# Earlier q/k projection, separate q and k arrival semaphores, and a reordered prologue and softmax-shift schedule in the four-engine attention pipeline

A Trainium2 kernel in raw Bass, reviewed for correctness before it was run.

## The reference

~~~python
import numpy as np
import jax
import jax.numpy as jnp
def _softmax(x, axis=-1):
    return jax.nn.softmax(x, axis=axis)
def _gelu(x):
    return jax.nn.gelu(x, approximate=True)
def _silu(x):
    return jax.nn.silu(x)
def _sigmoid(x):
    return jax.nn.sigmoid(x)
def _layernorm(x, axis=-1, eps=1e-05):
    m = jnp.mean(x, axis=axis, keepdims=True)
    v = jnp.var(x, axis=axis, keepdims=True)
    return (x - m) / jnp.sqrt(v + eps)
def _scatter_add(tgt, idx, src, axis=0):
    return tgt.at[idx].add(src)
def _segment_sum(src, seg, n):
    return jax.ops.segment_sum(src, seg, n)
kernel_name = 'mk_conv_seq_d1_conv_nchw512_r2_c1aab3'
def setup_inputs(seed: int=0):
    np.random.seed(seed)
    _w = jnp.asarray
    def _rec_inputs():
        import jax
        import jax.numpy as jnp
        _gk = jax.random.key(seed)
        x = 7.22e-05 + 1 * jax.random.normal(jax.random.fold_in(_gk, 1), (4, 256, 32, 32), jnp.float32)
        return x
    x = _rec_inputs()
    def _L0_conv_setup():
        import jax, jax.numpy as jnp
        import numpy as np
        C = 256
        CQK = C // 8
        key = jax.random.key(seed)
        ks = jax.random.split(key, 7)
        s = 0.02
        x = jax.random.normal(ks[0], (4, C, 32, 32), dtype=jnp.float32)
        Wq = jax.random.normal(ks[1], (CQK, C), dtype=jnp.float32) * s
        bq = jnp.zeros((CQK,), dtype=jnp.float32)
        Wk = jax.random.normal(ks[2], (CQK, C), dtype=jnp.float32) * s
        bk = jnp.zeros((CQK,), dtype=jnp.float32)
        Wv = jax.random.normal(ks[3], (C, C), dtype=jnp.float32) * s
        bv = jnp.zeros((C,), dtype=jnp.float32)
        return {'x': x, 'Wq': Wq, 'bq': bq, 'Wk': Wk, 'bk': bk, 'Wv': Wv, 'bv': bv}
    _L0_conv_all = _L0_conv_setup()
    _L0_conv_in = {k: v for k, v in _L0_conv_all.items() if k in ('Wq', 'bq', 'Wk', 'bk', 'Wv', 'bv')}
    del _L0_conv_all
    return {'x': x, 'L0_conv_Wq': _L0_conv_in['Wq'], 'L0_conv_bq': _L0_conv_in['bq'], 'L0_conv_Wk': _L0_conv_in['Wk'], 'L0_conv_bk': _L0_conv_in['bk'], 'L0_conv_Wv': _L0_conv_in['Wv'], 'L0_conv_bv': _L0_conv_in['bv']}
def reference(x, L0_conv_Wq, L0_conv_bq, L0_conv_Wk, L0_conv_bk, L0_conv_Wv, L0_conv_bv):
    import jax
    import jax.numpy as jnp
    def _L0_conv_ref(x, Wq, bq, Wk, bk, Wv, bv):
        import jax, jax.numpy as jnp
        import numpy as np
        C = 256
        CQK = C // 8
        B, Cc, W, H = x.shape
        N = W * H
        xf = x.reshape(B, Cc, N)
        q = jnp.einsum('oc,bcn->bon', Wq, xf) + bq[None, :, None]
        k = jnp.einsum('oc,bcn->bon', Wk, xf) + bk[None, :, None]
        v = jnp.einsum('oc,bcn->bon', Wv, xf) + bv[None, :, None]
        scores = jnp.einsum('bqi,bqj->bij', q, k)
        attn = jax.nn.softmax(scores, axis=-1)
        out = jnp.einsum('bcj,bij->bci', v, attn)
        return out.reshape(B, Cc, W, H) + x
    def _gn(v, G=32, eps=1e-05):
        B_, C_, H_, W_ = v.shape
        g = v.reshape(B_, G, C_ // G, H_, W_)
        m = jnp.mean(g, axis=(2, 3, 4), keepdims=True)
        s = jnp.var(g, axis=(2, 3, 4), keepdims=True)
        return ((g - m) / jnp.sqrt(s + eps)).reshape(v.shape)
    def _ln_c(v, eps=1e-06):
        m = jnp.mean(v, axis=1, keepdims=True)
        s = jnp.var(v, axis=1, keepdims=True)
        return (v - m) / jnp.sqrt(s + eps)
    def _ln_t(v, eps=1e-05):
        m = jnp.mean(v, axis=-1, keepdims=True)
        s = jnp.var(v, axis=-1, keepdims=True)
        return (v - m) / jnp.sqrt(s + eps)
    def _to_tokens(v):
        B_, C_, H_, W_ = v.shape
        return v.reshape(B_, C_, H_ * W_).transpose(0, 2, 1)
    def _from_tokens(t, like):
        B_, C_, H_, W_ = like.shape
        return t.transpose(0, 2, 1).reshape(B_, C_, H_, W_)
    x = _L0_conv_ref(x, L0_conv_Wq, L0_conv_bq, L0_conv_Wk, L0_conv_bk, L0_conv_Wv, L0_conv_bv)
    return x
_drawn_inputs = setup_inputs
def setup_inputs(seed=0):
    import zlib
    import numpy as np
    out = dict(_drawn_inputs(seed))
    spreads = {'L0_conv_bq': (0.0, 0.8), 'L0_conv_bk': (0.0, 0.8), 'L0_conv_bv': (0.0, 0.1)}
    factors = {'L0_conv_Wq': 4.268, 'L0_conv_Wk': 4.042, 'L0_conv_Wv': 3.241}
    for name, (base, spread) in spreads.items():
        noise = np.random.default_rng([zlib.crc32(name.encode()), seed]).standard_normal(out[name].shape)
        drawn = base * np.exp(spread * noise) if base else spread * noise
        out[name] = jnp.asarray(drawn.astype(out[name].dtype))
    for name, factor in factors.items():
        out[name] = (out[name] * factor).astype(out[name].dtype)
    return out
~~~

## The kernel before

This version passed the check below.

~~~python
from contextlib import ExitStack
import concourse.bass as bass
from concourse import mybir
def nonlocal_attention(nc, x, wqk_t, bias_qk, wv_t, bv, out):
    fp32 = mybir.dt.float32
    fp32r = mybir.dt.float32r
    ALU = mybir.AluOpType
    ACT = mybir.ActivationFunctionType
    AX = mybir.AxisListType
    P = 128
    BATCH, C, N = x.shape
    CQK = C // 8
    CT = C // P
    HALF = N // 2
    JT = N // P
    TH = JT // 2
    PER = 2 * JT
    RING = 4
    AHEAD = 2
    SHIFT = 3 * CQK
    K_A = SHIFT
    K_B = SHIFT + 2
    DMA = 16
    HI, LO = 0, 1
    S, QK, V, ROW = "scores", "project q, k", "project v", "shifts to rows"
    FRONT = {0: (S, 6, 0), 1: (S, 7, 0), 3: (QK, 0, 1), 4: (QK, 1, 1),
             7: (S, 0, 1), 8: (S, 1, 1), 9: (S, 2, 1), 10: (S, 3, 1), 11: (V, 0, 1),
             12: (S, 4, 1), 14: (S, 5, 1), 15: (V, 1, 1)}
    SLOT = {item[:2]: n % 2 for n, item in enumerate(FRONT.values())}
    ROWS = {5: (ROW, 1, 0), 13: (ROW, 0, 1)}
    x_v = x.rearrange("b (t p) n -> b p t n", p=P)
    out_v = out.rearrange("b (t p) n -> b p t n", p=P)
    ctx = ExitStack()
    with ctx:
        def sb(name, shape, dt=fp32):
            return ctx.enter_context(nc.sbuf_tensor(name, shape, dt))
        def sem(name):
            return ctx.enter_context(nc.semaphore(name))
        x_sb = sb("x_sb", [P, BATCH, CT, N])
        x_hi = sb("x_hi", [P, CT, N], fp32r)
        x_lo = sb("x_lo", [P, CT, N], fp32r)
        wqk = sb("wqk", [P, CT, P])
        wqk_hi = sb("wqk_hi", [P, CT, P], fp32r)
        wqk_lo = sb("wqk_lo", [P, CT, P], fp32r)
        wv = sb("wv", [P, CT, C])
        wv_hi = sb("wv_hi", [P, CT, C], fp32r)
        wv_lo = sb("wv_lo", [P, CT, C], fp32r)
        bias = sb("bias", [P, 1])
        lo_rows = sb("lo_rows", [P, 1])
        lo_bias = sb("lo_bias", [P, 1])
        bv_sb = sb("bv_sb", [P, CT])
        eye = sb("eye", [P, P])
        eye_r = sb("eye_r", [P, P], fp32r)
        ones = sb("ones", [P, N])
        qk_cut = sb("qk_cut", [P, N], fp32r)
        qk_parts = sb("qk_parts", [P, N], fp32r)
        q_a = sb("q_a", [P, N], fp32r)
        k_a = sb("k_a", [P, N], fp32r)
        q_b = sb("q_b", [P, N], fp32r)
        k_b = sb("k_b", [P, N], fp32r)
        v_hi = sb("v_hi", [P, JT, C], fp32r)
        v_lo = sb("v_lo", [P, JT, C], fp32r)
        dump = sb("dump", [P, 2, N])
        negmax = sb("negmax", [P, JT])
        rowsum = sb("rowsum", [P, JT])
        logsum = sb("logsum", [P, JT])
        shift = sb("shift", [P, JT])
        shift_parts = sb("shift_parts", [P, JT, 2], fp32r)
        w_full = sb("w_full", [P, RING, HALF])
        w_hi = sb("w_hi", [P, RING, HALF], fp32r)
        w_lo = sb("w_lo", [P, RING, HALF], fp32r)
        o_sb = sb("o_sb", [P, 2, CT, HALF])
        acc = ctx.enter_context(nc.psum_tensor("acc", [P, CT, HALF], fp32))
        st = ctx.enter_context(nc.psum_tensor("st", [P, 2, HALF], fp32))
        slot = [ctx.enter_context(nc.psum_tensor(f"slot{i}", [P, N], fp32)) for i in range(2)]
        x0_in = [sem("x0_in0"), sem("x0_in1")]
        x_in = sem("x_in")
        wqk_in = sem("wqk_in")
        wv_in = sem("wv_in")
        small_in = sem("small_in")
        consts = sem("consts")
        eye_made = sem("eye_made")
        wcut = sem("wcut")
        wsplit = sem("wsplit")
        x_cut = sem("x_cut")
        x_split = sem("x_split")
        qk_ready = sem("qk_ready")
        qk_cut_done = sem("qk_cut_done")
        qk_split = sem("qk_split")
        a_in = [sem("a_in0"), sem("a_in1")]
        qb_in = [sem("qb_in0"), sem("qb_in1")]
        kb_in = [sem("kb_in0"), sem("kb_in1")]
        scores_ready = sem("scores_ready")
        negmax_ready = sem("negmax_ready")
        rowsum_ready = sem("rowsum_ready")
        logsum_ready = sem("logsum_ready")
        shift_full = sem("shift_full")
        shift_cut = sem("shift_cut")
        shift_ready = sem("shift_ready")
        row_ready = sem("row_ready")
        row_put = sem("row_put")
        v_ready = sem("v_ready")
        v_cut = sem("v_cut")
        v_split = sem("v_split")
        st_ready = sem("st_ready")
        exp_done = sem("exp_done")
        w_cut = sem("w_cut")
        w_split = sem("w_split")
        av_done = sem("av_done")
        acc_read = sem("acc_read")
        out_sent = [sem("out_sent0"), sem("out_sent1")]
        sp_passed = sem("sp_passed")
        pool_passed = sem("pool_passed")
        act_passed = sem("act_passed")
        PRE = RING
        def cols(h):
            return slice(h * HALF, (h + 1) * HALF)
        def front(s, more):
            what, k, image = (FRONT | ROWS).get(s, (None, 0, 0))
            return (what, k, image) if image == 0 or more else (None, 0, 0)
        def place(s, b):
            return b + s // PER, s % PER // JT, s % JT
        def v_home(b, g):
            if b is None:
                return (acc, st)[g][:, :, :].rearrange("p i n -> p (i n)")
            return slot[SLOT[V, g]][:, :]
        block = ctx.enter_context(nc.Block())
        @block.sync
        def _(sp):
            for h in range(2):
                sp.sem_inc(out_sent[h], 1)
            sp.dma_start(wqk[:, :, :], wqk_t.rearrange("(t p) m -> p t m", p=P)).then_inc(wqk_in, DMA)
            for h in range(2):
                sp.dma_start(x_sb[:, 0, :, cols(h)], x_v[0, :, :, cols(h)]).then_inc(x0_in[h], DMA)
            sp.dma_start(wv[:, :, :], wv_t.rearrange("(t p) m -> p t m", p=P)).then_inc(wv_in, DMA)
            def stack(dst, row, src_row, n, h, done):
                sp.dma_start(dst[row * CQK:(row + n) * CQK, cols(h)].bitcast(fp32),
                             qk_parts[src_row * CQK:(src_row + n) * CQK, cols(h)].bitcast(fp32)).then_inc(done, DMA)
            def q_stack(dst, h, done):
                stack(dst, 0, 0, 2, h, done)
                stack(dst, 2, 0, 1, h, done)
            def k_stack(dst, h, done):
                stack(dst, 0, 2, 1, h, done)
                stack(dst, 1, 2, 2, h, done)
            def wait(done, count):
                sp.wait_ge(done, count)
                sp.sem_inc(sp_passed, 1)
            def stacks_a(b, first):
                for h in range(2):
                    wait(qk_split, 2 * b + h + 1)
                    if h == 0 and not first:
                        wait(scores_ready, JT * b)
                    q_stack(q_a, h, a_in[h])
                    k_stack(k_a, h, a_in[h])
            stacks_a(0, True)
            for h in range(2):
                q_stack(q_b, h, qb_in[h])
                k_stack(k_b, h, kb_in[h])
            def send(b, h):
                wait(acc_read, 2 * (2 * b + h) + 4)
                sp.dma_start(out_v[b, :, :, cols(h)], o_sb[:, h, :, :]).then_inc(out_sent[h], DMA)
            with sp.Fori(0, BATCH - 1) as b:
                stacks_a(b + 1, False)
                wait(st_ready, PER * b + JT)
                q_stack(q_b, 0, qb_in[0])
                send(b, 0)
                wait(st_ready, PER * b + JT + TH)
                k_stack(k_b, 0, kb_in[0])
                wait(st_ready, PER * b + PER)
                k_stack(k_b, 1, kb_in[1])
                q_stack(q_b, 1, qb_in[1])
                send(b, 1)
            send(BATCH - 1, 0)
            send(BATCH - 1, 1)
            for h in range(2):
                sp.wait_ge(out_sent[h], DMA * BATCH + 1)
        @block.gpsimd
        def _(pool):
            pool.dma_start(bias[:, :], bias_qk).then_inc(small_in, DMA)
            pool.dma_start(bv_sb[:, :], bv).then_inc(small_in, DMA)
            nc.gpsimd.memset(eye[:, :], 0.0).then_inc(eye_made, 1)
            pool.wait_ge(eye_made, 1)
            nc.gpsimd.affine_select(out=eye[:, :], in_=eye[:, :], compare_op=ALU.not_equal, fill=1.0,
                                    base=0, pattern=[[-1, P]], channel_multiplier=1).then_inc(eye_made, 1)
            for b in range(1, BATCH):
                if b == 2:
                    pool.wait_ge(a_in[1], 4 * DMA)
                pool.dma_start(x_sb[:, b, :, :], x_v[b]).then_inc(x_in, DMA)
                pool.wait_ge(x_in, DMA * b)
            with pool.Fori(0, BATCH - 1) as b:
                for h in range(2):
                    pool.wait_ge(x_cut, 2 * b + h + 3)
                    pool.sem_inc(pool_passed, 1)
                    nc.gpsimd.tensor_tensor(x_lo[:, :, cols(h)], x_sb[:, b + 1, :, cols(h)],
                                            x_hi[:, :, cols(h)].bitcast(fp32), ALU.subtract).then_inc(x_split, 1)
        @block.scalar
        def _(act):
            act.preload_act_table_set("natural_log_exp_and_others")
            act.wait_ge(wqk_in, DMA)
            nc.scalar.activation(wqk_hi[:, :, :], wqk[:, :, :], ACT.Copy).then_inc(wcut, 1)
            for h in range(2):
                act.wait_ge(x0_in[h], DMA)
                nc.scalar.activation(x_hi[:, :, cols(h)], x_sb[:, 0, :, cols(h)], ACT.Copy).then_inc(x_cut, 1)
            act.wait_ge(wv_in, DMA)
            nc.scalar.activation(wv_hi[:, :, :], wv[:, :, :], ACT.Copy).then_inc(wcut, 1)
            act.wait_ge(eye_made, 2)
            nc.scalar.activation(eye_r[:, :], eye[:, :], ACT.Copy).then_inc(wcut, 1)
            act.wait_ge(consts, 5)
            nc.scalar.activation(k_b[SHIFT:K_B, :], ones[SHIFT:K_B, :], ACT.Copy).then_inc(wcut, 1)
            def cut_qk(b, h, first):
                act.wait_ge(qk_ready, 2 * b + h + 1)
                if first:
                    act.wait_ge(wsplit, 3)
                nc.scalar.activation(qk_cut[:, cols(h)], slot[SLOT[QK, h]][:, 0:HALF], ACT.Identity,
                                     bias=lo_bias[:, :], scale=lo_rows[:, :]).then_inc(qk_cut_done, 1)
            def sum_exp(b, t):
                act.wait_ge(negmax_ready, JT * b + t + 1)
                nc.scalar.activation(dump[:, t % 2, :], slot[SLOT[S, t]][:, :], ACT.Exp,
                                     bias=negmax[:, t:t + 1], accum_out=rowsum[:, t:t + 1]).then_inc(rowsum_ready, 1)
            def log_sums(b, h):
                act.wait_ge(rowsum_ready, JT * b + TH * h + TH)
                nc.scalar.activation(logsum[:, TH * h:TH * h + TH], rowsum[:, TH * h:TH * h + TH],
                                     ACT.Ln).then_inc(logsum_ready, 1)
            def put_rows(b, h):
                act.wait_ge(row_ready, 2 * b + h + 1)
                nc.scalar.activation(q_b[SHIFT:K_B, cols(h)], st[0:2, 0, :], ACT.Copy).then_inc(row_put, 1)
            def cut_v(b, g, first):
                act.wait_ge(v_ready, 2 * b + g + 1)
                if not first:
                    act.wait_ge(av_done, PRE + PER * (b - 1) + JT + TH * g + TH)
                nc.scalar.activation(v_hi[:, TH * g:TH * g + TH, :], v_home(None if first else b, g)
                                     .rearrange("p (j c) -> p j c", c=C), ACT.Copy).then_inc(v_cut, 1)
            def exp(n, j):
                act.wait_ge(st_ready, n + 1)
                act.wait_ge(w_split, n + 1)
                nc.scalar.activation(w_full[:, j % RING, :], st[:, j % 2, :], ACT.Exp).then_inc(exp_done, 1)
            def cut_x(b, h):
                if h == 0:
                    act.wait_ge(x_in, DMA * b)
                    act.wait_ge(v_ready, 2 * b)
                    act.sem_inc(act_passed, 1)
                nc.scalar.activation(x_hi[:, :, cols(h)], x_sb[:, b, :, cols(h)], ACT.Copy).then_inc(x_cut, 1)
            for h in range(2):
                cut_qk(0, h, True)
            for g in range(2):
                cut_v(0, g, True)
            for t in range(TH):
                sum_exp(0, t)
            log_sums(0, 0)
            sum_exp(0, TH)
            put_rows(0, 0)
            for j in range(AHEAD):
                exp(j, j)
            sum_exp(0, TH + 1)
            def turn(b, more):
                for s in range(PER):
                    if s + AHEAD < PER or more:
                        exp(PER * b + s + AHEAD, (s + AHEAD) % JT)
                    if more and s < 2:
                        cut_x(b + 1, s)
                    what, t, image = front(s - 1, more)
                    if what == S:
                        sum_exp(b + image, t)
                        if t % TH == TH - 1:
                            log_sums(b + image, t // TH)
                    what, k, image = front(s, more)
                    if what == QK:
                        cut_qk(b + 1, k, False)
                    if what == V:
                        cut_v(b + 1, k, False)
                    if what == ROW:
                        put_rows(b + image, k)
            with act.Fori(0, BATCH - 1) as b:
                turn(b, True)
            turn(BATCH - 1, False)
        @block.vector
        def _(dve):
            dve.sem_inc(w_split, PRE)
            for row in range(4):
                nc.vector.memset(lo_rows[row * CQK:(row + 1) * CQK, :], float(row % 2)).then_inc(consts, 1)
            nc.vector.memset(ones[SHIFT:SHIFT + 32, :], 1.0).then_inc(consts, 1)
            dve.wait_ge(wcut, 1)
            nc.vector.tensor_tensor(wqk_lo[:, :, :], wqk[:, :, :], wqk_hi[:, :, :].bitcast(fp32),
                                    ALU.subtract).then_inc(wsplit, 1)
            for h in range(2):
                dve.wait_ge(x_cut, h + 1)
                nc.vector.tensor_tensor(x_lo[:, :, cols(h)], x_sb[:, 0, :, cols(h)],
                                        x_hi[:, :, cols(h)].bitcast(fp32), ALU.subtract).then_inc(x_split, 1)
            dve.wait_ge(wcut, 2)
            nc.vector.tensor_tensor(wv_lo[:, :, :], wv[:, :, :], wv_hi[:, :, :].bitcast(fp32),
                                    ALU.subtract).then_inc(wsplit, 1)
            dve.wait_ge(small_in, 2 * DMA)
            dve.wait_ge(consts, 4)
            nc.vector.tensor_tensor(lo_bias[:, :], bias[:, :], lo_rows[:, :], ALU.mult).then_inc(wsplit, 1)
            def split_qk(b, h, first):
                dve.wait_ge(qk_cut_done, 2 * b + h + 1)
                if not first:
                    dve.wait_ge(qb_in[h], 2 * DMA * b)
                    dve.wait_ge(kb_in[h], 2 * DMA * b)
                nc.vector.scalar_tensor_tensor(out=qk_parts[:, cols(h)], in0=slot[SLOT[QK, h]][:, 0:HALF], scalar=bias[:, :],
                                               in1=qk_cut[:, cols(h)].bitcast(fp32), op0=ALU.add, op1=ALU.subtract).then_inc(qk_split, 1)
            def row_max(b, t):
                dve.wait_ge(scores_ready, JT * b + t + 1)
                nc.vector.tensor_reduce(out=negmax[:, t:t + 1], in_=slot[SLOT[S, t]][:, :],
                                        op=ALU.max, axis=AX.X, negate=True).then_inc(negmax_ready, 1)
            def shifts(b, h, step):
                part = slice(TH * h, TH * h + TH)
                if step == 0:
                    dve.wait_ge(logsum_ready, 2 * b + h + 1)
                    nc.vector.tensor_tensor(shift[:, part], negmax[:, part], logsum[:, part],
                                            ALU.subtract).then_inc(shift_full, 1)
                elif step == 1:
                    dve.wait_ge(shift_full, 2 * b + h + 1)
                    nc.vector.tensor_copy(shift_parts[:, part, HI], shift[:, part]).then_inc(shift_cut, 1)
                else:
                    dve.wait_ge(shift_cut, 2 * b + h + 1)
                    nc.vector.tensor_tensor(shift_parts[:, part, LO], shift[:, part],
                                            shift_parts[:, part, HI].bitcast(fp32), ALU.subtract).then_inc(shift_ready, 1)
            def split_v(b, g, first):
                dve.wait_ge(v_cut, 2 * b + g + 1)
                part = slice(TH * g, TH * g + TH)
                nc.vector.tensor_tensor(v_lo[:, part, :], v_home(None if first else b, g)
                                        .rearrange("p (j c) -> p j c", c=C),
                                        v_hi[:, part, :].bitcast(fp32), ALU.subtract).then_inc(v_split, 1)
            def cut_w(n, j):
                dve.wait_ge(exp_done, n + 1)
                dve.wait_ge(av_done, n + 1)
                nc.vector.tensor_copy(w_hi[:, j % RING, :], w_full[:, j % RING, :]).then_inc(w_cut, 1)
            def split_w(n, j):
                dve.wait_ge(w_cut, n + 1)
                nc.vector.tensor_tensor(w_lo[:, j % RING, :], w_full[:, j % RING, :],
                                        w_hi[:, j % RING, :].bitcast(fp32), ALU.subtract).then_inc(w_split, 1)
            def finish(b, h, c):
                dve.wait_ge(av_done, PRE + PER * b + JT * h + JT)
                if c == 0:
                    dve.wait_ge(out_sent[h], DMA * b + 1)
                nc.vector.scalar_tensor_tensor(out=o_sb[:, h, c, :], in0=acc[:, c, :], scalar=bv_sb[:, c:c + 1],
                                               in1=x_sb[:, b, c, cols(h)], op0=ALU.add, op1=ALU.add).then_inc(acc_read, 1)
            for h in range(2):
                split_qk(0, h, True)
            for g in range(2):
                split_v(0, g, True)
            for t in range(TH + 1):
                row_max(0, t)
            for step in range(3):
                shifts(0, 0, step)
            row_max(0, TH + 1)
            for j in range(AHEAD):
                cut_w(j, j)
                split_w(j, j)
            def turn(b, more):
                for s in range(PER):
                    what, k, image = front(s - 1, more)
                    before, t, its = front(s - 2, more)
                    summed = before == S and t % TH == TH - 1
                    if summed:
                        shifts(b + its, t // TH, 0)
                    ahead = s + AHEAD < PER or more
                    if ahead:
                        cut_w(PER * b + s + AHEAD, (s + AHEAD) % JT)
                    if summed:
                        shifts(b + its, t // TH, 1)
                    if what == QK:
                        split_qk(b + 1, k, False)
                    if ahead:
                        split_w(PER * b + s + AHEAD, (s + AHEAD) % JT)
                    if summed:
                        shifts(b + its, t // TH, 2)
                    if what == V:
                        split_v(b + 1, k, False)
                    if s % JT == JT - 1:
                        for c in range(CT):
                            finish(b, s // JT, c)
                    what, k, image = front(s, more)
                    if what == S:
                        row_max(b + image, k)
                    if s == PER - 1 and more:
                        split_v(b + 1, 1, False)
            with dve.Fori(0, BATCH - 1) as b:
                turn(b, True)
            turn(BATCH - 1, False)
        @block.tensor
        def _(pe):
            pe.sem_inc(av_done, PRE)
            pe.sem_inc(acc_read, 2)
            def group(dst, terms):
                for i, (lhs, rhs) in enumerate(terms):
                    last = nc.tensor.matmul(dst, lhs, rhs, start=(i == 0), stop=(i == len(terms) - 1))
                return last
            def project_qk(b, h, first):
                if first:
                    pe.wait_ge(wsplit, 1)
                pe.wait_ge(x_split, 2 * b + h + 1)
                if not first:
                    pe.wait_ge(rowsum_ready, JT * b - 1 + h)
                terms = [(w[:, c, :], xs[:, c, cols(h)]) for c in range(CT)
                         for w, xs in ((wqk_hi, x_hi), (wqk_lo, x_hi), (wqk_hi, x_lo))]
                group(slot[SLOT[QK, h]][:, 0:HALF], terms).then_inc(qk_ready, 1)
            def scores(b, t, first):
                if t == 0:
                    if first:
                        pe.wait_ge(qk_split, 2)
                    for h in range(2):
                        pe.wait_ge(a_in[h], 4 * DMA * (b + 1))
                elif t in (2, 3):
                    pe.wait_ge(rowsum_ready, JT * b + t - 1)
                elif t in (4, 6):
                    pe.wait_ge(rowsum_ready, JT * b + t)
                elif t in (5, 7):
                    pe.wait_ge(v_split, 2 * b + (t - 3) // 2)
                for h in range(2):
                    last = nc.tensor.matmul(slot[SLOT[S, t]][:, cols(h)], q_a[0:K_A, t * P:(t + 1) * P],
                                            k_a[0:K_A, cols(h)], start=True, stop=True)
                last.then_inc(scores_ready, 1)
            def project_v(b, g, first):
                if first and g == 0:
                    pe.wait_ge(wsplit, 2)
                elif g == 0:
                    pe.wait_ge(rowsum_ready, JT * b + 3)
                elif not first:
                    pe.wait_ge(rowsum_ready, JT * b + 5)
                home = v_home(None if first else b, g)
                for jj in range(TH):
                    px = slice((TH * g + jj) * P, (TH * g + jj + 1) * P)
                    terms = [(xs[:, c, px], w[:, c, :]) for c in range(CT)
                             for xs, w in ((x_hi, wv_hi), (x_hi, wv_lo), (x_lo, wv_hi))]
                    last = group(home[:, jj * C:(jj + 1) * C], terms)
                last.then_inc(v_ready, 1)
            def rows(b, h, first):
                pe.wait_ge(shift_ready, 2 * b + h + 1)
                if first:
                    pe.wait_ge(v_split, 2)
                else:
                    pe.wait_ge(exp_done, PER * b + JT * h - 1)
                for t in range(TH):
                    last = nc.tensor.matmul(st[0:2, 0, t * P:(t + 1) * P], shift_parts[:, TH * h + t, :],
                                            eye_r[:, :], start=True, stop=True)
                last.then_inc(row_ready, 1)
            def scores_t(b, h, j):
                if j == 0:
                    pe.wait_ge(row_put, 2 * b + h + 1)
                    pe.wait_ge(qb_in[h], 2 * DMA * (b + 1))
                    if h == 0:
                        pe.wait_ge(kb_in[0], 2 * DMA * (b + 1))
                if j == TH and h == 0:
                    pe.wait_ge(kb_in[1], 2 * DMA * (b + 1))
                nc.tensor.matmul(st[:, j % 2, :], k_b[0:K_B, j * P:(j + 1) * P], q_b[0:K_B, cols(h)],
                                 start=True, stop=True).then_inc(st_ready, 1)
            def weigh_v(b, h, j):
                n = PER * b + JT * h + j
                r = j % RING
                if h == 0 and j in (0, TH):
                    pe.wait_ge(v_split, 2 * b + 1 + j // TH)
                pe.wait_ge(w_cut, n + 1)
                for c in range(CT):
                    ch = slice(c * P, (c + 1) * P)
                    if j == 0:
                        pe.wait_ge(acc_read, 2 * (2 * b + h) + c + 1)
                    for v in (v_hi, v_lo):
                        nc.tensor.matmul(acc[:, c, :], v[:, j, ch], w_hi[:, r, :],
                                         start=(j == 0 and v is v_hi), stop=False)
                pe.wait_ge(w_split, PRE + n + 1)
                for c in range(CT):
                    ch = slice(c * P, (c + 1) * P)
                    last = nc.tensor.matmul(acc[:, c, :], v_hi[:, j, ch], w_lo[:, r, :], start=False, stop=(j == JT - 1))
                last.then_inc(av_done, 1)
            for h in range(2):
                project_qk(0, h, True)
            for g in range(2):
                project_v(0, g, True)
            for t in range(TH + 1):
                scores(0, t, True)
            pe.wait_ge(wcut, 4)
            rows(0, 0, True)
            for j in range(AHEAD):
                scores_t(0, 0, j)
            scores(0, TH + 1, True)
            def turn(b, more):
                for s in range(PER):
                    if s + AHEAD < PER or more:
                        pe.wait_ge(exp_done, PER * b + s + AHEAD - 1)
                        scores_t(*place(s + AHEAD, b))
                    what, k, image = front(s, more)
                    if what == ROW:
                        rows(b + image, k, False)
                    weigh_v(b, s // JT, s % JT)
                    if what == S:
                        scores(b + image, k, False)
                    elif what == QK:
                        project_qk(b + 1, k, False)
                    elif what == V:
                        project_v(b + 1, k, False)
            with pe.Fori(0, BATCH - 1) as b:
                turn(b, True)
            turn(BATCH - 1, False)
_OUT = (4, 256, 32, 32)
def kernel(x, L0_conv_Wq, L0_conv_bq, L0_conv_Wk, L0_conv_bk, L0_conv_Wv, L0_conv_bv):
    import numpy as np
    import concourse.bacc as bacc
    from concourse.bass_utils import run_bass_kernel_spmd
    x, wq, bq, wk, bk, wv, bv = (np.asarray(a) for a in (
        x, L0_conv_Wq, L0_conv_bq, L0_conv_Wk, L0_conv_bk, L0_conv_Wv, L0_conv_bv))
    images, channels = x.shape[:2]
    arrays = {
        "x": np.ascontiguousarray(x.reshape(images, channels, -1)),
        "wqk_t": np.ascontiguousarray(np.concatenate([wq, wq, wk, wk], axis=0).T),
        "bias_qk": np.ascontiguousarray(np.concatenate([bq, bq, bk, bk])[:, None]),
        "wv_t": np.ascontiguousarray(wv.T),
        "bv": np.ascontiguousarray(bv.reshape(-1, 128).T),
    }
    nc = bacc.Bacc("TRN2", target_bir_lowering=False, num_devices=1)
    args = [nc.dram_tensor(n, a.shape, mybir.dt.from_np(a.dtype), kind="ExternalInput").ap() for n, a in arrays.items()]
    out = nc.dram_tensor("out", arrays["x"].shape, mybir.dt.float32, kind="ExternalOutput").ap()
    nonlocal_attention(nc, *args, out)
    r = run_bass_kernel_spmd(nc, [arrays], core_ids=[0])
    return r.results[0]["out"].reshape(x.shape)
~~~

## The change

The change shortens the path from one image's q/k projection to its first score rows. The projection for the next image moves one step earlier, and the k stack is sent before the q stack. Each stack now has its own semaphores, so score rows 0 to 3 need only the first half of q. The prologue starts the transposed scores before rows 4 and 5, ScalarE places the shift rows before it sums a score row, and VectorE runs the three shift instructions together.

~~~diff
--- before.py
+++ after.py
@@ -22,9 +22,9 @@
     K_B = SHIFT + 2
     DMA = 16
     HI, LO = 0, 1
     S, QK, V, ROW = "scores", "project q, k", "project v", "shifts to rows"
-    FRONT = {0: (S, 6, 0), 1: (S, 7, 0), 3: (QK, 0, 1), 4: (QK, 1, 1),
+    FRONT = {0: (S, 6, 0), 1: (S, 7, 0), 2: (QK, 0, 1), 3: (QK, 1, 1),
              7: (S, 0, 1), 8: (S, 1, 1), 9: (S, 2, 1), 10: (S, 3, 1), 11: (V, 0, 1),
              12: (S, 4, 1), 14: (S, 5, 1), 15: (V, 1, 1)}
     SLOT = {item[:2]: n % 2 for n, item in enumerate(FRONT.values())}
     ROWS = {5: (ROW, 1, 0), 13: (ROW, 0, 1)}
@@ -86,9 +86,10 @@
         x_split = sem("x_split")
         qk_ready = sem("qk_ready")
         qk_cut_done = sem("qk_cut_done")
         qk_split = sem("qk_split")
-        a_in = [sem("a_in0"), sem("a_in1")]
+        qa_in = [sem("qa_in0"), sem("qa_in1")]
+        ka_in = [sem("ka_in0"), sem("ka_in1")]
         qb_in = [sem("qb_in0"), sem("qb_in1")]
         kb_in = [sem("kb_in0"), sem("kb_in1")]
         scores_ready = sem("scores_ready")
         negmax_ready = sem("negmax_ready")
@@ -149,10 +150,10 @@
                 for h in range(2):
                     wait(qk_split, 2 * b + h + 1)
                     if h == 0 and not first:
                         wait(scores_ready, JT * b)
-                    q_stack(q_a, h, a_in[h])
-                    k_stack(k_a, h, a_in[h])
+                    k_stack(k_a, h, ka_in[h])
+                    q_stack(q_a, h, qa_in[h])
             stacks_a(0, True)
             for h in range(2):
                 q_stack(q_b, h, qb_in[h])
                 k_stack(k_b, h, kb_in[h])
@@ -183,9 +184,9 @@
             nc.gpsimd.affine_select(out=eye[:, :], in_=eye[:, :], compare_op=ALU.not_equal, fill=1.0,
                                     base=0, pattern=[[-1, P]], channel_multiplier=1).then_inc(eye_made, 1)
             for b in range(1, BATCH):
                 if b == 2:
-                    pool.wait_ge(a_in[1], 4 * DMA)
+                    pool.wait_ge(qa_in[1], 2 * DMA)
                 pool.dma_start(x_sb[:, b, :, :], x_v[b]).then_inc(x_in, DMA)
                 pool.wait_ge(x_in, DMA * b)
             with pool.Fori(0, BATCH - 1) as b:
                 for h in range(2):
@@ -246,19 +247,22 @@
                 cut_v(0, g, True)
             for t in range(TH):
                 sum_exp(0, t)
             log_sums(0, 0)
-            sum_exp(0, TH)
             put_rows(0, 0)
             for j in range(AHEAD):
                 exp(j, j)
-            sum_exp(0, TH + 1)
+            for j in range(2):
+                sum_exp(0, TH + j)
             def turn(b, more):
                 for s in range(PER):
                     if s + AHEAD < PER or more:
                         exp(PER * b + s + AHEAD, (s + AHEAD) % JT)
                     if more and s < 2:
                         cut_x(b + 1, s)
+                    what, k, image = front(s, more)
+                    if what == ROW:
+                        put_rows(b + image, k)
                     what, t, image = front(s - 1, more)
                     if what == S:
                         sum_exp(b + image, t)
                         if t % TH == TH - 1:
@@ -267,10 +271,8 @@
                     if what == QK:
                         cut_qk(b + 1, k, False)
                     if what == V:
                         cut_v(b + 1, k, False)
-                    if what == ROW:
-                        put_rows(b + image, k)
             with act.Fori(0, BATCH - 1) as b:
                 turn(b, True)
             turn(BATCH - 1, False)
         @block.vector
@@ -302,21 +304,18 @@
             def row_max(b, t):
                 dve.wait_ge(scores_ready, JT * b + t + 1)
                 nc.vector.tensor_reduce(out=negmax[:, t:t + 1], in_=slot[SLOT[S, t]][:, :],
                                         op=ALU.max, axis=AX.X, negate=True).then_inc(negmax_ready, 1)
-            def shifts(b, h, step):
+            def shifts(b, h):
                 part = slice(TH * h, TH * h + TH)
-                if step == 0:
-                    dve.wait_ge(logsum_ready, 2 * b + h + 1)
-                    nc.vector.tensor_tensor(shift[:, part], negmax[:, part], logsum[:, part],
-                                            ALU.subtract).then_inc(shift_full, 1)
-                elif step == 1:
-                    dve.wait_ge(shift_full, 2 * b + h + 1)
-                    nc.vector.tensor_copy(shift_parts[:, part, HI], shift[:, part]).then_inc(shift_cut, 1)
-                else:
-                    dve.wait_ge(shift_cut, 2 * b + h + 1)
-                    nc.vector.tensor_tensor(shift_parts[:, part, LO], shift[:, part],
-                                            shift_parts[:, part, HI].bitcast(fp32), ALU.subtract).then_inc(shift_ready, 1)
+                dve.wait_ge(logsum_ready, 2 * b + h + 1)
+                nc.vector.tensor_tensor(shift[:, part], negmax[:, part], logsum[:, part],
+                                        ALU.subtract).then_inc(shift_full, 1)
+                dve.wait_ge(shift_full, 2 * b + h + 1)
+                nc.vector.tensor_copy(shift_parts[:, part, HI], shift[:, part]).then_inc(shift_cut, 1)
+                dve.wait_ge(shift_cut, 2 * b + h + 1)
+                nc.vector.tensor_tensor(shift_parts[:, part, LO], shift[:, part],
+                                        shift_parts[:, part, HI].bitcast(fp32), ALU.subtract).then_inc(shift_ready, 1)
             def split_v(b, g, first):
                 dve.wait_ge(v_cut, 2 * b + g + 1)
                 part = slice(TH * g, TH * g + TH)
                 nc.vector.tensor_tensor(v_lo[:, part, :], v_home(None if first else b, g)
@@ -339,34 +338,29 @@
             for h in range(2):
                 split_qk(0, h, True)
             for g in range(2):
                 split_v(0, g, True)
-            for t in range(TH + 1):
+            for t in range(TH):
                 row_max(0, t)
-            for step in range(3):
-                shifts(0, 0, step)
-            row_max(0, TH + 1)
+            shifts(0, 0)
             for j in range(AHEAD):
                 cut_w(j, j)
+                row_max(0, TH + j)
                 split_w(j, j)
             def turn(b, more):
                 for s in range(PER):
                     what, k, image = front(s - 1, more)
                     before, t, its = front(s - 2, more)
                     summed = before == S and t % TH == TH - 1
                     if summed:
-                        shifts(b + its, t // TH, 0)
+                        shifts(b + its, t // TH)
                     ahead = s + AHEAD < PER or more
                     if ahead:
                         cut_w(PER * b + s + AHEAD, (s + AHEAD) % JT)
-                    if summed:
-                        shifts(b + its, t // TH, 1)
                     if what == QK:
                         split_qk(b + 1, k, False)
                     if ahead:
                         split_w(PER * b + s + AHEAD, (s + AHEAD) % JT)
-                    if summed:
-                        shifts(b + its, t // TH, 2)
                     if what == V:
                         split_v(b + 1, k, False)
                     if s % JT == JT - 1:
                         for c in range(CT):
@@ -399,15 +393,18 @@
             def scores(b, t, first):
                 if t == 0:
                     if first:
                         pe.wait_ge(qk_split, 2)
-                    for h in range(2):
-                        pe.wait_ge(a_in[h], 4 * DMA * (b + 1))
+                    pe.wait_ge(qa_in[0], 2 * DMA * (b + 1))
+                    pe.wait_ge(ka_in[0], 2 * DMA * (b + 1))
+                    pe.wait_ge(ka_in[1], 2 * DMA * (b + 1))
                 elif t in (2, 3):
                     pe.wait_ge(rowsum_ready, JT * b + t - 1)
                 elif t in (4, 6):
                     pe.wait_ge(rowsum_ready, JT * b + t)
-                elif t in (5, 7):
+                if t == TH:
+                    pe.wait_ge(qa_in[1], 2 * DMA * (b + 1))
+                if t in (5, 7):
                     pe.wait_ge(v_split, 2 * b + (t - 3) // 2)
                 for h in range(2):
                     last = nc.tensor.matmul(slot[SLOT[S, t]][:, cols(h)], q_a[0:K_A, t * P:(t + 1) * P],
                                             k_a[0:K_A, cols(h)], start=True, stop=True)
@@ -467,15 +464,16 @@
             for h in range(2):
                 project_qk(0, h, True)
             for g in range(2):
                 project_v(0, g, True)
-            for t in range(TH + 1):
+            for t in range(TH):
                 scores(0, t, True)
             pe.wait_ge(wcut, 4)
             rows(0, 0, True)
             for j in range(AHEAD):
                 scores_t(0, 0, j)
-            scores(0, TH + 1, True)
+            for j in range(2):
+                scores(0, TH + j, True)
             def turn(b, more):
                 for s in range(PER):
                     if s + AHEAD < PER or more:
                         pe.wait_ge(exp_done, PER * b + s + AHEAD - 1)
~~~

## The check

The check is the build for the chip, then a run in the instruction-level simulator with its race detector on. The run must end, and the outputs must be finite and agree with the reference within bounds. The ways it can end:

A. it passes
B. a data race: two accesses to the same memory (SBUF, PSUM or DRAM) that nothing orders, a PSUM bank conflict among them
C. a semaphore race: a wait that different increments can meet, or an increment or clear that is not ordered with a wait and can change what the wait sees
D. deadlock or hang: instructions wait on each other for ever, whether the build finds the cycle, the simulator stops, or the run times out
E. NaN or inf turns up in an output or on the way
F. wrong values: finite, but they differ from the reference by more than the check allows
G. a read of memory that was never written or still holds another tile's data, or an access out of bounds
H. the build refuses the kernel: no space, an operand or instruction that the hardware rules do not allow, or a check of the builder such as low-precision accumulation
I. the chip stops the program with an error

## The review, before the run

**Split arrival semaphores (riskiest).** `qa_in[h]` and `ka_in[h]` each take two DMAs of 16 per image, so 32(b+1) is the full total for image b.
- Rows 0–3 read `q_a` columns 0–511 and all of `k_a`. `t == 0` waits on `qa_in[0]`, `ka_in[0]` and `ka_in[1]`.
- Rows 4–7 read `q_a` columns 512–1023. `if t == TH` waits on `qa_in[1]`. It is a separate `if`, so t=4 keeps its `rowsum_ready` wait, and t=5 and t=7 keep `v_split`.
- The Trainium skill's DMA page warns that a later transfer can fill an earlier count. Here image b+1's stacks follow `wait(scores_ready, JT * b)`, called with b+1. That is 8(b+1), after PE has passed every wait of image b.
- Pool's `pool.wait_ge(qa_in[1], 2 * DMA)` is met by image 0 alone. Image 1's increments need `x_split` from Pool's later loop.

**`q_a`, `k_a`, `qk_parts` reuse.** The same `scores_ready` wait covers overwriting the stacks. `split_qk(b+1, h)` waits for image b's `qb_in[h]` and `kb_in[h]`. The A-stack reads of `qk_parts` are closed through PE: `qa_in[1]` is waited on at row 4, and `project_qk(b+1, 0)` needs `rowsum_ready` 8b+7, which includes row 6. The later `qa_in[1]` wait therefore still precedes the overwrite.

**Slots.** `SLOT` is unchanged because the order of `FRONT` is unchanged.
- Projection half 0 (step 2, slot 0) follows row 6 with `rowsum_ready` 8b+7. Half 1 (step 3, slot 1) follows row 7 with 8b+8. Each sum follows its `row_max`, so both readers are done.
- Row 0 at step 7 follows `weigh_v` n=16b+7, which needs VectorE's step-5 `split_w`. Both `split_qk` calls (steps 3 and 4) come earlier.
- The PSUM page makes same-bank access by two engines an error; no such pair is left unordered.

**Deadlock, steps 2–5.**
- PE step 2 needs ScalarE's step-1 sum and `x_split`, from `cut_x` at step 0.
- ScalarE step 2 runs `exp` 16b+4, sums row 7, takes logs, then cuts q/k half 0. It needs PE's step-2 projection only for the last.
- VectorE step 3 runs `shifts(b, 1)` on those logs, then `cut_w` 16b+5 (ScalarE step 3), then `split_qk`.
- PE step 5 `rows(b, 1)` needs that shift and `exp_done` 16b+7 (ScalarE step 4). `put_rows` follows at ScalarE step 5. No cycle.

**Deadlock, steps 11–14.** Row 3's sum and logs are at ScalarE step 11, before `cut_v`. `shifts(b+1, 0)` opens VectorE step 12, and `rows(b+1, 0)` runs at PE step 13 with `exp_done` 16b+15 from ScalarE step 12. `put_rows` now precedes the row-4 sum, and nothing it needs depends on that sum. `scores_t` at step 14 waits on `row_put`.

**Prologue.** PE runs rows 0–3, shift rows, two transposed scores, rows 4–5. `rows` waits on `v_split` 2, so `st` is free of the v projection. Row 4 reuses slot 1 after `rowsum_ready` 4; row 5 reuses slot 0, covered by the same count. VectorE does `cut_w(0)`, `row_max` 4, `split_w(0)`, then the same for 1. ScalarE does both exponentials, then sums 4 and 5. PE does not wait for those sums until row 6 (`rowsum_ready` 6), in turn 0.

**Shifts.** Counts stay 2b+h+1 through `shift_full`, `shift_cut` and `shift_ready`. Each same-engine read keeps its wait, and `negmax` is ordered through `logsum_ready`.

**Other.** `dump` slots are rewritten only after the `rowsum_ready` chain. The `w_*` ring waits are unchanged. The last turn drops next-image work through `front`. No stale `a_in` or three-argument `shifts` call remains. The arithmetic and its operands are the same.

Least trust: the `qa_in[1]` wait delayed to row 4, since earlier ordering leaned on both halves arriving by row 0.

A 88%, B 4%, C 2%, D 3%, E 0.5%, F 1%, G 0.5%, H 0.8%, I 0.2%

Forecast: A.

## The result

The version passed the check.

## Which parts matter

Each of these was run through the same check:

- the change without its part at lines 306 to 357 (from `def shifts(b, h, step):`) of the kernel before: deadlocked ("DeadlockException: Deadlock detected! / simulate(): machine quiescent with 11 timeline(s) still parked — deadlock: /   core 0 I-191: parked on SemWait { wait: SyncWait { sync_type: semaphore, id: 110, ant_name: Some("x_cut"), wait_mode: sem_ge_reg, wait_value: None, wait_reg: Some("Pool_tmp_188") }, receive_overhead_ns: 8 }")

## Why

**Prologue order, decided by a run.** PE's new prologue is `for t in range(TH):` scores, then `rows(0, 0, True)`, then two `scores_t`, and only then `scores(0, TH + j, True)`. `rows` waits on `shift_ready` 1 with only four score rows issued.

VectorE now meets this. It takes the maxima of rows 0 to 3, calls `shifts(0, 0)`, and reaches `row_max(0, TH + j)` afterwards, inside the loop with `cut_w` and `split_w`.

The run without lines 306 to 357 restores VectorE's old prologue. There `for t in range(TH + 1): row_max(0, t)` stands before the shift steps, so the maximum of row 4 waits for `scores_ready` 5. On PE, `rows(0, 0, True)` stands before row 4, and on VectorE row 4's maximum stands before the shifts. PE waits for VectorE's `shift_ready` 1, and VectorE waits for PE's fifth row. That cycle is certain from the code.

The tool line names Pool on `x_cut`, which fits a victim. The prologue raises `x_cut` to 2, and Pool's first wait on it (b = 0, h = 0) needs 3. ScalarE reaches `cut_x` only after `put_rows(0, 0)`, which waits on PE's `row_ready`.

By line count, line 357 is the call of shift step 0 in `turn`. The removal of the calls for steps 1 and 2 lies after it, so that variant would also have lacked `shift_ready` in the loop. The run does not separate the two defects, but the prologue cycle comes first in code order.

**Split arrival counts.** Each of the four semaphores gains 2 × 16 per image, so 32(b+1) is the whole total through image b. Rows 0 to 3 read the first half of `q_a` and all of `k_a`, and three waits at `t == 0` cover that. Row 4 adds `pe.wait_ge(qa_in[1], 2 * DMA * (b + 1))`.

Image b+1's stacks cannot add to these counts early, because SP first passes `wait(scores_ready, JT * b)`, called with b+1, which is 8(b+1). Making the new `if t == TH` an `elif` would have skipped it, since t = 4 already matches `elif t in (4, 6)`. Rows 4 to 7 would then have read `q_a` without that wait (not run).

**`qk_parts` overwritten one step earlier.** The B-stack reads are closed by `qb_in[h]` and `kb_in[h]` in `split_qk`. The A-stack reads are closed through PE: `project_qk(b+1, 0)` needs `rowsum_ready` 8b+7, which includes row 6, and row 6 follows row 4's wait on `qa_in[1]`.

**Slots.** The order of items in `FRONT` is unchanged, so `SLOT` is unchanged. Half 0 of the projection follows row 6 in slot 0 after 8b+7 sums. Half 1 follows row 7 in slot 1 after 8b+8. The next image's row 0 waits for `qa_in[0]`, which SP starts only after `qk_split` for half 0, so both readers of slot 0 are done. `ka_in[1]` does the same for slot 1.

**Steps 11 to 13.** ScalarE sums row 3 and takes its logs at step 11. VectorE runs `shifts(b+1, 0)` at step 12, and PE runs `rows(b+1, 0)` at step 13. `put_rows` may therefore stand before the sum of row 4 on ScalarE, because nothing it needs depends on that sum.

**Not settled.** No run isolates the semaphore split, the earlier projection or the `put_rows` move. Any gain in time is also unshown.

## On a chip

A simulator pass does not sample the chip's own DMA and engine timing. The Trainium skill's page on PSUM says overlapping accesses by two engines to one bank and quadrant raise an error on hardware and can corrupt data, so safety there rests on the waits in the code. Whether the chip's rounding to `fp32r` matches the simulator's is covered by nothing shown.

## The review in hindsight

The forecast was right. The deciding work was the step-by-step pairing of engines, together with closing the semaphore totals: "That is 8(b+1), after PE has passed every wait of image b."

There is one real gap. The only run with a part left out deadlocked with VectorE's old prologue order restored, yet the prologue paragraph says "VectorE does `cut_w(0)`, `row_max` 4, `split_w(0)`" and leaves out the fact that matters. `shifts(0, 0)` now precedes row 4's maximum, and PE's new order requires this. The conclusion was sound, but the line that closes the cycle was not named. The place given least trust, the `qa_in[1]` wait, was isolated by no run; only the passing run of the whole version exercised it.

The reuse of slot 0 by row 0 was argued through `weigh_v` and `split_w`. That holds, but the wait on `qa_in[0]` gives the order more directly.

## What to carry to other kernels

When a change moves an instruction on one in-order engine past another that waits for a second engine, check that the second engine's order was moved to match. Write both lists side by side, prologue included, and look for a wait that now stands before the work it depends on. The engine a deadlock message names may be a victim, as Pool on `x_cut` was here, so trace back to the pair that wait on each other. When one arrival semaphore is split, recount the full total per image and check that no later transfer can add to it before the wait is passed, unless its issuer has already waited for the counted transfers, as Pool does on `x_in`; the Trainium skill's page on DMA shows that a shared count can be filled by a later transfer.
